# A change to a kernel

A Trainium2 kernel in raw Bass. Each change is traced through the code before it is run; then its result is given, and at the end why.

## The inputs

From the reference program:

~~~python
kernel_name = 'mk_vit_tower_postln_d1_tok_img256_r4_409163'
~~~

The reference program's inputs, by name, type and shape:

~~~text
x: float32 [8, 64, 128, 64]
L0_tok_W: float32 [64, 1152]
L0_ffn_router_w: float32 [8, 64]
L0_ffn_w1: float32 [8, 64, 64]
L0_ffn_b1: float32 [8, 64]
L0_ffn_w2: float32 [8, 64, 64]
L0_ffn_b2: float32 [8, 64]
~~~

## The kernel

This version passes the check below. Parts that the changes do not touch are left out, as marked.

~~~python
import math
from contextlib import ExitStack
import numpy as np
import concourse.bass as bass
from concourse import mybir
F32 = mybir.dt.float32
F16 = mybir.dt.float16
BF16 = mybir.dt.bfloat16
ALU = mybir.AluOpType
ACT = mybir.ActivationFunctionType
AX = mybir.AxisListType
B, C, T, V = 8, 64, 128, 64
PATCH, STRIDE = 16, 8
NP = (T + STRIDE - PATCH) // STRIDE + 1
NM = T // STRIDE
NF = 2 * (PATCH // 2 + 1)
FH = NF // 2
D = 64
E = 8
HALF = STRIDE // 2
BP = B // 2
NT = BP * NP
NTOK = 128 * NT
QC = 1024
NQ = NTOK // QC
PAIRS = NT // 2
BATCHES = ((0, 1), (1, 3), (3, 5), (5, 8))
BATCH_AT = (3, 12, 21)
EARLY = 2
BUSY_AHEAD, BUSY_BEHIND = 14, (4, 6)
LATE_SQUARES = {10: 6, 16: 7}
LATE_HIGHS = {12: 5, 22: 6, 30: 7}
LATE_NORMS = {12: 6, 18: 7}
NS = NQ * NT
NC = NQ * PAIRS
SLOT_BANK = (0, 2)
def slot_of(s):
    return s % 2
def sums_bank(q):
    return 4 + 2 * ((q + 1) % 2)
def sums_part_at(q):
    return 17 if q < NQ - 1 else 3
def batch_of(g):
    return [n for n, (a, b) in enumerate(BATCHES) if a <= g < b][0]
(SUM_HH, LEAST, INV_H, MINUS_MEAN, MEAN8, VAR_H, VAR_S, COV, SUM8, OF_H, OF_S, VAR_OUT, INV_OUT, KAPPA, SHARE, DEN,
 SUM_SS, SUM_HS, NORM, INV, ALPHA, ONE, TWO, VAR) = range(24)
ROWS = 24
NPAIR = E // 2
G = 8
NG = NT // G
TP = G // 2
HID = NPAIR * 128
BLK = TP * 128
PARTS = 3
STEPS = 12
PIECES = [(z, 0, TP) for z in range(NG - 1)] + [(NG - 1, 0, TP // 2), (NG - 1, TP // 2, TP)]
MASKS = 2 * PARTS
XR = 3
XLEN = NM * HALF * V
CONSTS = 128 + HALF * NF + E + D + 1 + G
LATE_CONSTS = MASKS + 128
# ... lines 62 to 91 left out
def tower(nc, x, W, router_w, w1, b1, w2, b2, consts, out):
    ctx = ExitStack()
    with ctx:
        def sb(name, shape, dt):
            return ctx.enter_context(nc.sbuf_tensor(name, shape, dt))
        def sem(name):
            return ctx.enter_context(nc.semaphore(name))
        cst = sb("cst", [128, CONSTS], F32)
        ident = cst[:, 0:128]
        dft = cst[:, 128:128 + HALF * NF].rearrange("p (s g) -> p s g", s=HALF)
        at = 128 + HALF * NF
# ... lines 103 to 105 left out
        minus_half = cst[:, at + D + 1:at + D + 1 + G]
        ident16 = sb("ident16", [128, 128], F16)
        sel = sb("sel", [128, HID], F16)
        cst2 = sb("cst2", [128, LATE_CONSTS], F32)
        part_mask, to_rows = cst2[:, 0:MASKS], cst2[0:E, MASKS:]
# ... lines 111 to 114 left out
        probs = ring[:, 0:8 * QC].rearrange("p (i q) -> p i q", i=8)
        probs_lo = ring[:, 8 * QC:12 * QC].bitcast(F16).rearrange("p (i q) -> p i q", i=8)
        sums = sb("sums", [128, B * (NM + 1) * V], F32)
        prod = sums[:, :].rearrange("p (b m c v) -> p b m c v", b=BP, m=NM + 1, c=2)
        outT = sums[:, 0:NTOK]
        big = sb("big", [128, NTOK], F32)
        hilo, lohi = (big[:, i * NTOK // 2:(i + 1) * NTOK // 2].bitcast(F16) for i in range(2))
        h = sb("h", [128, NT, D], F32)
        f = sb("f", [128, NT, D], F32)
        wraw = f[0:D, 0:NF, :]
        wdft = [h[:, NF * i:NF * i + NF, :].rearrange("p (r f) o -> p r f o", r=2) for i in range(2)]
        wsum = [h[:, 2 * NF + 14 * i:2 * NF + 14 * i + 14, :] for i in range(2)]
        fs = sb("fs", [128, NT, 2 * D], F16)
        sel_f = fs[:, 0:2 * HID // (2 * D), :].rearrange("p j o -> p (j o)").bitcast(F32)
        squares = sb("squares", [128, 2, G, D], F32)
# ... lines 130 to 135 left out
        w1s = sb("w1s", [128, HID], F32)
        routers = sb("routers", [128, 2 * E], F32)
        b2raw = sb("b2raw", [E, D], F32)
        b2f = sb("b2f", [128, 4, D], F32)
# ... lines 140 to 142 left out
        b1s = sb("b1s", [128, NPAIR], F32)
        hT = big[:, 0:NTOK // 2]
        comb = sb("comb", [128, 2, TP, 128], F16)
        combT = sb("combT", [128, 2, BLK], F16)
        late = ring[:, 0:15 * 512].rearrange("p (i t) -> p i t", t=512)
        hid, hidc, yT = late[:, 0:4], late[:, 4:8], late[:, 8:10]
        sq_o = late[:, 13, :].rearrange("p (j o) -> p j o", o=D)
        sq_s, by_s = squares[:, 0], squares[:, 1]
        sq_h = rtmp[:, 0:G, :].rearrange("p (j o) k -> p j (o k)", o=1)
        combine = comb.rearrange("p i j (n k) -> p i (j n) k", n=2)
        ps = ctx.enter_context(nc.psum_tensor("ps", [128, 4096], F32))
        def bank(i, n=1):
            return ps[:, 512 * i:512 * (i + n)]
        def pieces_of(z):
            return [w for w, piece in enumerate(PIECES) if piece[0] == z]
        def result_bank(w):
            return bank(7) if w == NG else bank(5)
        def part_bank(x, b):
            return bank(sums_bank(x) + b) if x < NQ - 1 else bank(5 + b)
        b2_rows = bank(6)[:, 256:256 + D]
        s_cst, s_self, s_wg, s_xe, s_w, s_w1r = (sem(n) for n in ("s_cst", "s_self", "s_wg", "s_xe", "s_w", "s_w1r"))
        s_xb = [sem(f"s_x{i}") for i in range(XR)]
# ... lines 165 to 172 left out
        (s_mean, s_hc, s_hcsq, s_vh, s_at, s_spc, s_spq, s_cr, s_vs, s_cov, s_den, s_n2, s_inv, s_var, s_istd, s_ab, s_scaled, s_of_s, s_ln,
         s_htr, s_htev, s_lg, s_gap, s_route, s_centred, s_tanh, s_comb, s_ctr, s_cev, s_up, s_gelu, s_ex, s_hw, s_dn, s_yev, s_y, s_z,
         s_osq, s_var2, s_istd2, s_fin, s_out) = (sem(n) for n in (
             "s_mean", "s_hc", "s_hcsq", "s_vh", "s_at", "s_spc", "s_spq", "s_cr", "s_vs", "s_cov", "s_den", "s_n2", "s_inv", "s_var",
             "s_istd", "s_ab", "s_scaled", "s_of_s", "s_ln", "s_htr", "s_htev", "s_lg", "s_gap", "s_route", "s_centred", "s_tanh",
             "s_comb", "s_ctr", "s_cev", "s_up", "s_gelu", "s_ex", "s_hw", "s_dn", "s_yev", "s_y", "s_z", "s_osq",
             "s_var2", "s_istd2", "s_fin", "s_out"))
        s_w2c, s_last = sem("s_w2c"), sem("s_last")
        s_ch = [sem(f"s_ch{i}") for i in range(3)]
        block = ctx.enter_context(nc.Block())
        def chained(eng, s, base=0):
            n = [0]
            def then(ins):
                n[0] += 1
                ins.then_inc(s, 1)
                eng.wait_ge(s, base + n[0])
            return then
# ... lines 190 to 192 left out
        def _(sp):
            sp.dma_start(wraw, W.rearrange("o (g c) -> o g c", c=C)).then_inc(s_wg, 16)
            def swapped(i):
                sp.wait_ge(s_hilo[i % 2], 16 * (i // 2 + 1))
                at = slice(1024 * i, 1024 * i + 1024)
                for rows in (0, 64):
                    sp.dma_start(lohi[64 - rows:128 - rows, at], hilo[rows:rows + 64, at]).then_inc(s_lohi[i % 2], 16)
            def transposed(i):
                sp.wait_ge(s_fs, i + 1)
                if i >= 1:
                    swapped(i - 1)
                if i >= 2:
                    sp.wait_ge(s_lohi[i % 2], 32 * (i // 2))
                sp.dma_start_transpose(hilo[:, 1024 * i:1024 * i + 1024].rearrange("p (j t) -> p j t", t=128),
                                       fs[:, G * i:G * i + G, :].rearrange("p j o -> p (j o)")).then_inc(s_hilo[i % 2], 16)
# ... lines 208 to 213 left out
            for half in range(2):
                rows = slice(64 * half, 64 * half + 64)
                sp.dma_start(w1s[rows].rearrange("p (e k) -> p e k", e=E),
                             w1.rearrange("e d k -> d e k")).then_inc(s_w, 16)
                with nc.allow_non_contiguous_dma(reason="512 floats"):
                    sp.dma_start(routers[rows, E * half:E * half + E], router_w.rearrange("e d -> d e")).then_inc(s_w, 16)
                sp.dma_start(w2s[rows], w2[half:E:2].rearrange("i k o -> k i o")).then_inc(s_w1r, 16)
                with nc.allow_non_contiguous_dma(reason="512 floats"):
                    sp.dma_start(b1s[rows], b1[half:E:2].rearrange("i k -> k i")).then_inc(s_w1r, 16)
            for i in range(NG):
                transposed(i)
            swapped(NG - 1)
            for w, (g, p0, p1) in enumerate(PIECES):
                if g < NG - 1:
                    sp.wait_ge(s_fin, w + 1)
                else:
                    sp.wait_ge(s_last, w - NG + 2)
                n0 = g * G % NP
# ... lines 232 to 236 left out
        def _(pool):
            pool.memset(routers[:, :], 0.0).then_inc(s_zero, 1)
            pool.memset(comb[:, :, :, :], 0.0).then_inc(s_zero, 1)
            pool.memset(halves_of[:, :], -0.5).then_inc(s_zero, 1)
            pool.wait_ge(s_xb[1], 16)
            pool.wait_ge(s_xc[1], 16)
            for half in range(2):
                rows = slice(64 * half, 64 * half + 64)
                pool.dma_start(xedge[rows], x[:, :, T - 1, :].rearrange("b c v -> c b v")).then_inc(s_xe, 16)
            pool.dma_start(b2raw[:, :], b2).then_inc(s_b2r, 16)
            pool.wait_ge(s_cst, 16)
            nc.gpsimd.tensor_copy(ident16[:, :], ident).then_inc(s_id16, 1)
            pool.wait_ge(s_self, 32)
            nc.gpsimd.tensor_copy(sel[:, :], sel_f).then_inc(s_id16, 1)
            gt, pool_ts = nc.gpsimd.tensor_tensor, nc.gpsimd.tensor_scalar
            def sl(n):
                return slice(n * G, n * G + G)
            def wide(v):
                return v.unsqueeze(2).to_broadcast([128, G, D])
# ... lines 256 to 263 left out
            def scalars(n):
                a, b = BATCHES[n]
                t = slice(a * G, b * G)
                def row(i):
                    return stat[:, i, t]
                halves = halves_of[:, t]
                pool.wait_ge(s_cov, b)
                pool.wait_ge(s_vh, min(b, NG))
                gt(row(SUM_SS), row(SUM8), row(SUM8), ALU.mult)
                gt(row(SUM_HS), row(SUM8), row(MEAN8), ALU.mult)
# ... lines 274 to 309 left out
            for w, (z, p0, p1) in enumerate(PIECES):
                t = slice(G * z + 2 * p0, G * z + 2 * p1)
                pool.wait_ge(s_var2, w + 1)
                then(pool_ts(stat[:, VAR_OUT, t], stat[:, VAR_OUT, t], 1.0 / D, 1e-5, ALU.mult, ALU.add))
                gt(stat[:, INV_OUT, t], stat[:, VAR_OUT, t], minus_half[:, 0:2 * (p1 - p0)], ALU.pow).then_inc(s_istd2, 1)
                if z < NG - 1:
                    pool.wait_ge(s_istd2, w + 1)
                    gt(h[:, t, :], h[:, t, :], wide(stat[:, INV_OUT, t]), ALU.mult).then_inc(s_fin, 1)
        @block.tensor
        def _(pe):
            mm = nc.tensor.matmul
            pe.wait_ge(s_cst, 16)
            pe.wait_ge(s_wg, 16)
            for g in range(NF):
                for rows in (0, 64):
                    last = mm(ps[rows:rows + 64, 2048 + D * g:2048 + D * g + D], wraw[:, g, :], ident[0:D, 0:D],
                              start=True, stop=True)
            last.then_inc(s_wfold, 1)
            def product(b, q, s):
                return mm(bank(2 * (b % 2) + q).rearrange("p (m v) -> p m v", v=V), weff[:, s, :],
                          xring[:, b % XR, 8 * q:8 * q + 8, s, :], start=(s == 0), stop=(s == HALF - 1))
            def loaded(b):
                pe.wait_ge(s_xb[b % XR], 16 * (b // XR + 1))
                pe.wait_ge(s_xc[b % XR], 16 * (b // XR + 1))
            def kept_busy(n):
                for i in range(n):
                    mm(bank(7)[:, 0:128], ident, ident, start=True, stop=True)
            def first_products():
                for b, s in ((0, 0), (0, 1), (0, 2), (1, 0), (1, 1), (1, 2), (0, 3), (1, 3)):
                    pe.wait_ge(s_weff, s + 1)
                    if s == 0:
                        loaded(b)
                    for q in range(2):
                        last = product(b, q, s)
                    if s == HALF - 1:
                        last.then_inc(s_prod, 1)
                    if b == 0 and s < 2:
                        kept_busy(BUSY_BEHIND[s])
            def products(b):
                loaded(b)
                pe.wait_ge(s_prodev, b - 1)
                for q in range(2):
                    for s in range(HALF):
                        last = product(b, q, s)
                last.then_inc(s_prod, 1)
            def tokens(i):
                bp, n0 = i // 2, 8 * (i % 2)
                pe.wait_ge(s_prodev, 2 * bp + 2)
                pe.wait_ge(s_padev, 1)
                pe.wait_ge(s_b2, 1)
                if i >= 2:
                    pe.wait_ge(s_h, i - 1)
                for k in range(8):
                    for s in range(2):
                        last = mm(bank(4 + i % 2 * 2 + s)[:, 64 * k:64 * k + 64],
                                  prod[64 * s:64 * s + 64, bp, n0 + k + s, :, :].rearrange("p c v -> p (c v)"),
                                  ident[64 * s:64 * s + 64, 64 * s:64 * s + 64], is_transpose=True, start=True, stop=True)
                last.then_inc(s_tr, 1)
            kept_busy(BUSY_AHEAD)
            first_products()
            pe.wait_ge(s_xe, 32)
            pe.wait_ge(s_wpad, 1)
            mm(bank(7).rearrange("p (b v) -> p b v", v=V), wpad[:, :], xedge[:, :, :],
               start=True, stop=True).then_inc(s_pad, 1)
            pe.wait_ge(s_self, 32)
            pe.wait_ge(s_b2r, 16)
            mm(b2_rows, to_rows, b2raw[:, :], start=True, stop=True).then_inc(s_b2c, 1)
            for b in range(2, B):
                products(b)
                if b % 2 == 0:
                    tokens(b - 2)
                    tokens(b - 1)
            highs = (hilo[0:64, :], lohi[64:128, :])
            lows = (lohi[0:64, :], hilo[64:128, :])
            def scores(s):
                k, q0 = s % NT, s // NT * QC
                if s >= 2:
                    pe.wait_ge(s_pr, s - 1)
                for of_k, of_q in ((highs, highs), (highs, lows), (lows, highs)):
                    for m in (0, 64):
                        for r in range(2):
                            last = mm(bank(SLOT_BANK[slot_of(s)] + r)[m:m + 64, :],
                                      of_k[r][:, 128 * k + m:128 * k + m + 64],
                                      of_q[r][:, q0 + 512 * r:q0 + 512 * r + 512],
                                      start=(of_k is highs and of_q is highs), stop=(of_k is lows),
                                      skip_group_check=True)
                last.then_inc(s_sc, 1)
            def high_sums(g, crossed):
                pe.wait_ge(s_pr, 4 * g + 4)
                q = 2 * g // PAIRS
                if g % (PAIRS // 2) == 0 and q >= 2 and not crossed:
                    pe.wait_ge(s_spc, 2 * q - 2)
                    pe.wait_ge(s_cr, 2 * q - 2)
                for s in range(4 * g, 4 * g + 4):
                    for m in (0, 64):
                        for r in range(2):
                            half = 1 - r if crossed else r
                            last = mm(bank(sums_bank(s // NT) + half)[m:m + 64, :], fs[64 * r:64 * r + 64, s % NT, m:m + 64],
                                      probs[64 * r:64 * r + 64, s % 8, :].bitcast(BF16)[:, 1024 * half + 1:
                                                                                       1024 * half + 1024:2],
                                      start=(s % NT == 0 and not crossed), stop=False, skip_group_check=True)
                last.then_inc(s_ph if crossed else s_straight, 1)
            def low_sums(g, crossed):
                pe.wait_ge(s_lo, 4 * g + 4)
                for c in (2 * g, 2 * g + 1):
                    for e in range(2):
                        s = 2 * c + e
                        for r in range(2):
                            half = 1 - r if crossed else r
                            last = mm(bank(sums_bank(s // NT) + half)[64 * e:64 * e + 64, :], fs[64 * r:64 * r + 64, s % NT, 0:64],
                                      probs_lo[64 * r:64 * r + 64, s % 8, 512 * half:512 * half + 512],
                                      start=False, stop=(s % NT >= NT - 2), skip_group_check=True)
                if not crossed:
                    last.then_inc(s_pv, 1)
            def sums_tokens(x, b):
                if b == 0:
                    pe.wait_ge(s_oev, x + 1)
                if x == NQ - 1:
                    pe.wait_ge(s_cev, 1)
                for k in range(4):
                    t = G * x + 4 * b + k
                    last = mm(part_bank(x, b)[:, (D + 1) * k:(D + 1) * (k + 1)], outT[:, 128 * t:128 * t + 128], centred_both,
                              start=True, stop=True)
                last.then_inc(s_at, 1)
            def token_transposes(y):
                pe.wait_ge(s_ln, y + 1)
                if y == 0:
                    pe.wait_ge(s_spc, 2 * NQ - 2)
                    pe.wait_ge(s_cr, 2 * NQ - 2)
                if y >= 1:
                    pe.wait_ge(s_centred, y)
                for p in range(TP):
                    last = mm(bank(7)[:, 128 * p:128 * p + 128],
                              h[:, G * y + 2 * p:G * y + 2 * p + 2, :].rearrange("p j o -> p (j o)"), ident,
                              is_transpose=True, start=True, stop=True)
                last.then_inc(s_htr, 1)
            def router_logits(y):
                pe.wait_ge(s_w, 64)
                pe.wait_ge(s_htev, y + 1)
                for p in range(TP):
                    last = mm(bank(7)[:, 2 * E * p:2 * E * p + 2 * E], hT[:, BLK * y + 128 * p:BLK * y + 128 * p + 128],
                              routers[:, :], start=True, stop=True)
                last.then_inc(s_lg, 1)
            def combine_transposes(y):
                pe.wait_ge(s_comb, y + 1)
                if y >= 1:
                    pe.wait_ge(s_cev, y)
                if y == 1:
                    pe.wait_ge(s_spc, 2 * NQ)
                    pe.wait_ge(s_cr, 2 * NQ)
                for p in range(TP):
                    last = mm(bank(6).bitcast(F16)[:, 128 * p:128 * p + 128], comb[:, y % 2, p, :],
                              ident16[:, :], is_transpose=True, start=True, stop=True)
                last.then_inc(s_ctr, 1)
            def up(u):
                y, i = u // NPAIR, u % NPAIR
                if u >= 1:
                    pe.wait_ge(s_gelu, 2 * u)
                for r in range(2):
                    rows = slice(64 * r, 64 * r + 64)
                    last = mm(bank(r), w1s[rows, 128 * i:128 * i + 128], hT[rows, BLK * y:BLK * y + BLK],
                              start=True, stop=True)
                last.then_inc(s_up, 1)
            def expand(u):
                y, i = u // NPAIR, u % NPAIR
                pe.wait_ge(s_cev, y + 1)
                if u >= 1:
                    pe.wait_ge(s_hw, 2 * u)
                for r in range(2):
                    rows = slice(64 * r, 64 * r + 64)
                    last = mm(bank(2 + r), sel[rows, 128 * i:128 * i + 128], combT[rows, y % 2, :], start=True, stop=True)
                last.then_inc(s_ex, 1)
            def beside(q, t):
                at = t - sums_part_at(q)
                if at == 0:
                    sums_tokens(q - 1, 0)
                if at == 3:
                    sums_tokens(q - 1, 1)
                if q == NQ - 1:
                    if t == 19:
                        token_transposes(0)
                    if t == 21:
                        router_logits(0)
                    if t == 30:
                        token_transposes(1)
                    if t == PAIRS - 1:
                        combine_transposes(0)
                        pe.wait_ge(s_pr, NQ * NT - 1)
                        up(0)
            pe.wait_ge(s_hilo[0], 16)
            pe.wait_ge(s_lohi[0], 32)
            pe.wait_ge(s_prodev, B - 1)
            scores(0)
            tokens(B - 2)
            tokens(B - 1)
            pe.wait_ge(s_prodev, B)
            for c in range(NC + 3):
                t = c % PAIRS
                crossed = c % 2 == 1
                of_high, of_low = c // 2 - 1, c // 2 - 1 if crossed else c // 2 - 2
                if c == NC + 1:
                    pe.wait_ge(s_pr, NS)
                    expand(0)
                if PAIRS < c <= NC:
                    beside((c - 1) // PAIRS, (c - 1) % PAIRS)
                if 0 < c < PAIRS and t % 4 == 0:
                    i = t // 4
                    pe.wait_ge(s_hilo[i % 2], 16 * (i // 2 + 1))
                    pe.wait_ge(s_lohi[i % 2], 32 * (i // 2 + 1))
                if 0 < c < NC:
                    scores(2 * c)
                if c < NC:
                    scores(2 * c + 1)
                if crossed and c >= 3:
                    pe.wait_ge(s_straight, c // 2)
                elif c >= 4:
                    pe.wait_ge(s_ph, c // 2 - 1)
                if c == 2:
                    pe.wait_ge(s_h, NG)
                if of_low >= 0:
                    low_sums(of_low, crossed)
                if 0 <= of_high < NC // 2:
                    high_sums(of_high, crossed)
            pe.wait_ge(s_w2c, 1)
            def down(u):
                y, i = u // NPAIR, u % NPAIR
                if u == 0:
                    pe.wait_ge(s_oev, NQ)
                if i == 0 and y >= 1:
                    pe.wait_ge(s_yev, y)
                pe.wait_ge(s_hw, 2 * u + 2)
                if i == 0:
                    for n in range(2):
                        mm(bank(4)[64 * n:64 * n + 64, :], b2s[:, n, :], combT[:, y % 2, :],
                           start=True, stop=False, skip_group_check=True)
                for n in range(2):
                    last = mm(bank(4)[64 * n:64 * n + 64, :], w2s[:, i, :], hidc[:, (2 * u + n) % 4, :],
                              start=False, stop=(i == NPAIR - 1), skip_group_check=True)
                last.then_inc(s_dn, 1)
            def result(w):
                z, p0, p1 = PIECES[w]
                pe.wait_ge(s_yev, w + 1)
                if w == NG:
                    pe.wait_ge(s_centred, NG)
                elif z >= 1:
                    pe.wait_ge(s_z, z)
                else:
                    pe.wait_ge(s_spc, 2 * NQ)
                    pe.wait_ge(s_cr, 2 * NQ)
                for p in range(p0, p1):
                    last = mm(result_bank(w)[:, 128 * p:128 * p + 128], yT[:, z % 2, 128 * p:128 * p + 128], ident,
                              is_transpose=True, start=True, stop=True)
                last.then_inc(s_y, 1)
            for g in range(NG + 1):
                for i in range(NPAIR):
                    u = NPAIR * g + i
                    if u == 0:
                        up(1)
                    if 2 <= u < NPAIR * NG:
                        up(u)
                    if 1 <= u < NPAIR * NG:
                        expand(u)
                    if 1 <= u <= NPAIR * NG:
                        down(u - 1)
                    if i == 0 and g + 1 < NG:
                        router_logits(g + 1)
                    if g == 0 and i < 2:
                        sums_tokens(NQ - 1, i)
                    if i == 1 and g >= 1:
                        for w in pieces_of(g - 1):
                            result(w)
                    if i == 2 and g + 2 < NG:
                        token_transposes(g + 2)
                    if i == 3 and g + 1 < NG:
                        combine_transposes(g + 1)
        @block.scalar
        def _(act):
            a = nc.scalar.activation
            act.dma_start(cst[:, :], consts[:, 0:CONSTS]).then_inc(s_cst, 16)
            def load(b):
                act.dma_start(xring[64:128, b % XR, :, :, :].rearrange("p m s v -> p m (s v)"),
                              x_h[b, 1]).then_inc(s_xc[b % XR], 16)
            for b in range(XR):
                load(b)
            act.dma_start(sel_f, consts[:, CONSTS:CONSTS + HID]).then_inc(s_self, 16)
            act.dma_start(cst2[:, :], consts[:, CONSTS + HID:]).then_inc(s_self, 16)
            act.wait_ge(s_cst, 16)
            a(rsmall[:, 7, 0:1], ident[:, 0:1], ACT.Copy)
            def h_squares(i):
                act.wait_ge(s_h, i + 1)
                if i >= 2:
                    act.wait_ge(s_ss, i - 1)
                a(squares[:, i % 2], h[:, G * i:G * i + G, :], ACT.Square).then_inc(s_sqf, 1)
            def high_of_f(i):
                act.wait_ge(s_f, i + 1)
                a(fs[:, G * i:G * i + G, 0:D], f[:, G * i:G * i + G, :], ACT.Copy).then_inc(s_fhi, 1)
            for b in range(B):
                act.wait_ge(s_prod, b + 1)
                if b + XR < B:
                    load(b + XR)
                a(prod[:, b // 2, 0:NM, b % 2, :], bank(2 * (b % 2), 2).rearrange("p (m v) -> p m v", v=V),
                  ACT.Copy).then_inc(s_prodev, 1)
                if b == 1:
                    act.wait_ge(s_pad, 1)
                    a(prod[:, :, NM, :, :], bank(7).rearrange("p (b c v) -> p b c v", c=2, v=V),
                      ACT.Copy).then_inc(s_padev, 1)
                if b >= 2 and b % 2 == 0:
                    h_squares(b - 2)
                    if b >= 3:
                        high_of_f(b - 3)
                    h_squares(b - 1)
                if b >= 3 and b % 2 == 1:
                    high_of_f(b - 3)
            def sl(n):
                return slice(n * G, n * G + G)
            def centred_squared(i):
                act.wait_ge(s_hc, i + 1)
                if i >= 1:
                    act.wait_ge(s_vh, i)
                a(sq_h, h[:, sl(i), :], ACT.Square).then_inc(s_hcsq, 1)
            def part(x, b):
                return part_bank(x, b)[:, 0:4 * (D + 1)].rearrange("p (k o) -> p k o", o=D + 1)[:, :, 0:D]
            def sums_copied(x, b):
                act.wait_ge(s_at, 2 * x + b + 1)
                if x == 0 and b == 0:
                    act.wait_ge(s_fs, NG)
                a(f[:, G * x + 4 * b:G * x + 4 * b + 4, :], part(x, b), ACT.Copy).then_inc(s_spc, 1)
            def sums_squared(x, b):
                if x == 0 and b == 0:
                    act.wait_ge(s_ss, NG)
                if x >= 1:
                    act.wait_ge(s_vs, x)
                act.wait_ge(s_spc, 2 * x + b + 1)
                t = slice(G * x + 4 * b, G * x + 4 * b + 4)
                a(sq_s[:, 4 * b:4 * b + 4, :], f[:, t, :], ACT.Square).then_inc(s_spq, 1)
            def sums_scaled(y, j0, j1):
                if j0 == 0:
                    act.wait_ge(s_ab, batch_of(y) + 1)
                    act.wait_ge(s_spc, 2 * y + 2)
                    act.wait_ge(s_cov, y + 1)
                for j in range(G * y + j0, G * y + j1):
                    last = a(f[:, j, :], f[:, j, :], ACT.Copy, scale=stat[:, OF_S, j:j + 1])
                if j1 == G:
                    last.then_inc(s_of_s, 1)
            def transposed_out(y):
                act.wait_ge(s_htr, y + 1)
                a(hT[:, BLK * y:BLK * y + BLK], bank(7), ACT.Copy).then_inc(s_htev, 1)
            def gap_tanh(q):
                act.wait_ge(s_gap, q + 1)
                if q >= 1:
                    act.wait_ge(s_route, STEPS * q)
                a(rsmall[:, 3, :], rsmall[:, 2, :], ACT.Tanh, scale=0.5)
                a(rsmall[:, 5, :], rsmall[:, 2, :], ACT.Tanh, scale=-0.5).then_inc(s_tanh, 1)
            def combine_out(g):
                act.wait_ge(s_ctr, g + 1)
                if g >= 2:
                    act.wait_ge(s_dn, 4 * (g - 1))
                a(combT[:, g % 2, :], bank(6).bitcast(F16)[:, 0:BLK], ACT.Copy).then_inc(s_cev, 1)
            def result_out(w):
                z, p0, p1 = PIECES[w]
                act.wait_ge(s_dn, 4 * z + 4)
                if z == 0:
                    act.wait_ge(s_ph, NC // 2)
                    act.wait_ge(s_lo, NS)
                if z >= 2:
                    act.wait_ge(s_y, z - 1)
                a(yT[:, z % 2, 128 * p0:128 * p1], bank(4)[:, 128 * p0:128 * p1], ACT.Copy).then_inc(s_yev, 1)
            def out_squares(w):
                z, p0, p1 = PIECES[w]
                act.wait_ge(s_z, w + 1)
                a(sq_o[:, 2 * p0:2 * p1, :], h[:, G * z + 2 * p0:G * z + 2 * p1, :], ACT.Square).then_inc(s_osq, 1)
            def gelu(u, r):
                act.wait_ge(s_up, u + 1)
                if u >= 2:
                    act.wait_ge(s_hw, 2 * u + r - 3)
                a(hid[:, (2 * u + r) % 4, :], bank(r), ACT.Gelu, bias=b1s[:, u % 4:u % 4 + 1]).then_inc(s_gelu, 1)
            def beside(q, t):
                if q <= NG // 2:
                    if t in (6, 13):
                        centred_squared(2 * q - 2 + t // 13)
                at = t - sums_part_at(q)
                if at in (1, 4):
                    sums_copied(q - 1, at // 4)
                if at in (2, 5):
                    sums_squared(q - 1, at // 4)
                if q == NQ - 1:
                    if 14 <= t <= 17:
                        sums_scaled(0, 2 * t - 28, 2 * t - 26)
                    if t == 20:
                        transposed_out(0)
                    if 24 <= t <= 27:
                        sums_scaled(1, 2 * t - 48, 2 * t - 46)
                    if t == 25:
                        gap_tanh(0)
                    if t == PAIRS - 1:
                        a(rsmall[:, 7, 0:1], ident[:, 0:1], ACT.Gelu)
                        combine_out(0)
            for s in range(NS):
                q, k = s // NT, s % NT
                if s in LATE_SQUARES:
                    h_squares(LATE_SQUARES[s])
                if s in LATE_HIGHS:
                    high_of_f(LATE_HIGHS[s])
                act.wait_ge(s_sc, s + 1)
                if s >= 8:
                    act.wait_ge(s_ph, s // 4 - 1)
                    act.wait_ge(s_lo, s - 7)
                a(probs[:, s % 8, :], bank(SLOT_BANK[slot_of(s)], 2), ACT.Exp,
                  accum_out=rowsum[:, s:s + 1]).then_inc(s_pr, 1)
                if q >= 1 and k % 2:
                    beside(q, k // 2)
            act.wait_ge(s_w1r, 64)
            act.wait_ge(s_ph, NC // 2 - 1)
            act.wait_ge(s_lo, NS - 4)
            for g in range(NG + 1):
                for i in range(NPAIR):
                    u, y, q, z = NPAIR * g + i, g + 2, g + 1, g - 1
                    if u < NPAIR * NG:
                        gelu(u, 0)
                        gelu(u, 1)
                    if u == 0:
                        transposed_out(1)
                    if i == 0 and z >= 0:
                        for w in pieces_of(z):
                            result_out(w)
                    if g == 0 and i in (1, 2):
                        sums_copied(NQ - 1, i - 1)
                        sums_squared(NQ - 1, i - 1)
                    if i < 2 and y < NG:
                        sums_scaled(y, 4 * i, 4 * i + 4)
                    if i == 2 and q < NG:
                        gap_tanh(q)
                    if i == 2 and y < NG:
                        transposed_out(y)
                    if i == 3 and q < NG:
                        combine_out(q)
                    if i == 3 and z >= NG - 2:
                        for w in pieces_of(z):
                            out_squares(w)
                    if i == 0 and 0 <= z - 1 < NG - 2:
                        for w in pieces_of(z - 1):
                            out_squares(w)
        @block.vector
        def _(dve):
            tt, ts, cp, red = nc.vector.tensor_tensor, nc.vector.tensor_scalar, nc.vector.tensor_copy, nc.vector.tensor_reduce
            stt = nc.vector.scalar_tensor_tensor
            def wide(v, n, d=D):
                return v.unsqueeze(2).to_broadcast([128, n, d])
            dve.wait_ge(s_wfold, 1)
            raw = ps[:, 2048:2048 + NF * D].rearrange("p (r f o) -> p r f o", r=2, o=D)
            def folded(ins, n):
                ins.then_inc(s_fold, 1)
                dve.wait_ge(s_fold, n)
            for s in range(HALF):
                taps = dft[:, s, :].rearrange("p (r f) -> p r f", r=2).unsqueeze(3).to_broadcast([128, 2, FH, D])
                w, v = wdft[s % 2], wsum[s % 2]
                folded(tt(w, raw, taps, ALU.mult), 5 * s + 1)
                folded(tt(v[:, 0:FH], w[:, 0], w[:, 1], ALU.add), 5 * s + 2)
                folded(tt(v[:, FH:FH + 4], v[:, 0:4], v[:, 4:8], ALU.add), 5 * s + 3)
                folded(tt(v[:, 0:2], v[:, FH:FH + 2], v[:, FH + 2:FH + 4], ALU.add), 5 * s + 4)
                folded(tt(v[:, 2], v[:, 0], v[:, 8], ALU.add), 5 * s + 5)
                tt(weff[:, s, 0:D], v[:, 2], v[:, 1], ALU.add)
                tt(weff[:, s, D:2 * D], v[:, 2], v[:, 1], ALU.subtract).then_inc(s_weff, 1)
            dve.wait_ge(s_weff, HALF)
            red(wpad[:, :], weff[:, :, :].rearrange("p s k -> p k s"), AX.X, ALU.add).then_inc(s_wpad, 1)
            then = chained(dve, s_ch[0])
            dve.wait_ge(s_self, 32)
            dve.wait_ge(s_b2c, 1)
            then(cp(b2f[:, 0, :], b2_rows))
            then(red(rsmall[:, 5, 0:1], b2f[:, 0, :], AX.X, ALU.add))
            then(ts(rsmall[:, 6, 0:1], rsmall[:, 5, 0:1], -1.0 / D, None, ALU.mult))
            then(ts(b2f[:, 0, :], b2f[:, 0, :], rsmall[:, 6, 0:1], None, ALU.add))
            for part in range(PARTS):
                then(cp(b2p[:, part, :], b2f[:, part, :]))
                if part + 1 < PARTS:
                    then(tt(b2f[:, part + 1, :], b2f[:, part, :], b2p[:, part, :], ALU.subtract))
            for n in range(2):
# ... lines 787 to 791 left out
            def tokens_out(i):
                dve.wait_ge(s_tr, i + 1)
                red(h[:, 8 * i:8 * i + 8, :], bank(4 + i % 2 * 2, 2).rearrange("p (s n o) -> p n o s", s=2, o=D),
                    AX.X, ALU.add).then_inc(s_h, 1)
            def norms(i):
                sl = slice(G * i, G * i + G)
                dve.wait_ge(s_sqf, i + 1)
                then(red(stat[:, SUM_HH, sl], squares[:, i % 2], AX.X, ALU.add))
                ts(stat[:, LEAST, sl], stat[:, SUM_HH, sl], 1e-24, None, ALU.max).then_inc(s_ss, 1)
# ... lines 801 to 805 left out
            def low_part(s):
                dve.wait_ge(s_pr, s + 1)
                if s >= 8:
                    dve.wait_ge(s_pv, s // 4 - 1)
                tt(probs_lo[:, s % 8, :], probs[:, s % 8, :], probs[:, s % 8, :].bitcast(BF16)[:, 1:2 * QC:2],
                   ALU.subtract).then_inc(s_lo, 1)
            def sums_out(q):
                dve.wait_ge(s_pv, (q + 1) * PAIRS // 2)
                cp(outT[:, q * QC:q * QC + QC], bank(sums_bank(q), 2)).then_inc(s_oev, 1)
            then = chained(dve, s_ch[1])
            def sl(n):
                return slice(n * G, n * G + G)
            def mean(i):
                if i == 0:
                    dve.wait_ge(s_f, NG)
                then(red(stat[:, SUM8, sl(i)], h[:, sl(i), :], AX.X, ALU.add))
                ts(stat[:, MEAN8, sl(i)], stat[:, SUM8, sl(i)], 8.0 / D, None, ALU.mult)
                ts(stat[:, MINUS_MEAN, sl(i)], stat[:, SUM8, sl(i)], -1.0 / D, None, ALU.mult).then_inc(s_mean, 1)
            def centred(i):
                dve.wait_ge(s_mean, i + 1)
                tt(h[:, sl(i), :], h[:, sl(i), :], wide(stat[:, MINUS_MEAN, sl(i)], G), ALU.add).then_inc(s_hc, 1)
            def token_variance(i):
                dve.wait_ge(s_hcsq, i + 1)
                red(stat[:, VAR_H, sl(i)], sq_h, AX.X, ALU.add).then_inc(s_vh, 1)
            def sums_crossed(x, b):
                t = slice(G * x + 4 * b, G * x + 4 * b + 4)
                dve.wait_ge(s_spc, 2 * x + b + 1)
                dve.wait_ge(s_hc, x + 1)
                if x >= 1:
                    dve.wait_ge(s_cov, x)
                part = part_bank(x, b)[:, 0:4 * (D + 1)].rearrange("p (k o) -> p k o", o=D + 1)
                cp(stat[:, SUM8, t].unsqueeze(2), part[:, :, D:D + 1])
                tt(by_s[:, 4 * b:4 * b + 4, :], h[:, t, :], f[:, t, :], ALU.mult).then_inc(s_cr, 1)
            def sums_variance(x):
                dve.wait_ge(s_spq, 2 * x + 2)
                red(stat[:, VAR_S, sl(x)], sq_s, AX.X, ALU.add).then_inc(s_vs, 1)
            def covariance(x):
                dve.wait_ge(s_cr, 2 * x + 2)
                red(stat[:, COV, sl(x)], by_s, AX.X, ALU.add).then_inc(s_cov, 1)
            def denominators(n):
                t = slice(BATCHES[n][0] * G, BATCHES[n][1] * G)
                then(red(stat[:, DEN, t], rowsum[:, :].rearrange("p (q k) -> p k q", q=NQ)[:, t, :], AX.X, ALU.add))
                nc.vector.reciprocal(stat[:, DEN, t], stat[:, DEN, t]).then_inc(s_den, 1)
            def scaled(y):
                dve.wait_ge(s_ab, batch_of(y) + 1)
                tt(h[:, sl(y), :], h[:, sl(y), :], wide(stat[:, OF_H, sl(y)], G), ALU.mult).then_inc(s_scaled, 1)
            def normed(y):
                dve.wait_ge(s_scaled, y + 1)
                dve.wait_ge(s_of_s, y + 1)
                tt(h[:, sl(y), :], h[:, sl(y), :], f[:, sl(y), :], ALU.add).then_inc(s_ln, 1)
            def w2_centred():
                dve.wait_ge(s_w1r, 64)
                then(red(rsmall[:, 5, 0:NPAIR], w2s[:, :, :], AX.X, ALU.add))
                then(ts(rsmall[:, 6, 0:NPAIR], rsmall[:, 5, 0:NPAIR], -1.0 / D, None, ALU.mult))
                tt(w2s[:, :, :], w2s[:, :, :], wide(rsmall[:, 6, 0:NPAIR], NPAIR), ALU.add).then_inc(s_w2c, 1)
            def final_variance(w):
                z, p0, p1 = PIECES[w]
                t = slice(G * z + 2 * p0, G * z + 2 * p1)
                dve.wait_ge(s_osq, w + 1)
                red(stat[:, VAR_OUT, t], sq_o[:, 2 * p0:2 * p1, :], AX.X, ALU.add).then_inc(s_var2, 1)
            def last_scaled(w):
                z, p0, p1 = PIECES[w]
                t = slice(G * z + 2 * p0, G * z + 2 * p1)
                dve.wait_ge(s_istd2, w + 1)
                tt(h[:, t, :], h[:, t, :], wide(stat[:, INV_OUT, t], 2 * (p1 - p0)), ALU.mult).then_inc(s_last, 1)
            def by_tile(v):
                return v.rearrange("p (t e) -> p t e", e=E)
            def R(i):
                return by_tile(rtmp[:, i, :])
            def of_tile(i):
                return wide(rsmall[:, i, :], G, E)
            numbers = enum.unsqueeze(1).to_broadcast([128, G, E])
            NEEDS = {1: 0, 2: 1, 3: 2, 4: 3, 5: 4, 6: 5, 7: 6, 8: 7, 9: 2, 10: 9, 11: 10, 12: 11}
            def logits_out(y):
                dve.wait_ge(s_lg, y + 1)
                logits = by_tile(bank(7)[:, 0:G * E])
                then(red(rsmall[:, 0, :], logits, AX.X, ALU.max))
                tt(R(0), logits, of_tile(0), ALU.subtract).then_inc(s_centred, 1)
            def route(y, step):
                copies = combine[:, y % 2, :, 0:2 * E * PARTS].rearrange("p j (c e) -> p j c e", e=2 * E)
                high, low = copies[:, :, :, 0:E], copies[:, :, :, E:2 * E]
                if step in NEEDS:
                    dve.wait_ge(s_route, STEPS * y + NEEDS[step] + 1)
                else:
                    dve.wait_ge(s_centred, y + 1)
                if step == 0:
                    stt(R(2), R(0), 0.0, numbers, ALU.is_equal, ALU.mult).then_inc(s_route, 1)
                if step == 1:
                    red(rsmall[:, 1, :], R(2), AX.X, ALU.min).then_inc(s_route, 1)
                if step == 2:
                    tt(R(3), numbers, of_tile(1), ALU.is_equal).then_inc(s_route, 1)
# ... lines 897 to 904 left out
                if step == 6:
                    red(rsmall[:, 4, :], R(6), AX.X, ALU.min).then_inc(s_route, 1)
                if step == 7:
                    tt(R(7), numbers, of_tile(4), ALU.is_equal).then_inc(s_route, 1)
# ... lines 909 to 921 left out
            def weigh(u, r):
                dve.wait_ge(s_gelu, 2 * u + r + 1)
                dve.wait_ge(s_ex, u + 1)
                if u >= 2:
                    dve.wait_ge(s_dn, u - 1)
                i = (2 * u + r) % 4
                tt(hidc[:, i, :], hid[:, i, :], bank(2 + r), ALU.mult).then_inc(s_hw, 1)
            def result_added(w):
                z, p0, p1 = PIECES[w]
                t = slice(G * z + 2 * p0, G * z + 2 * p1)
                dve.wait_ge(s_y, w + 1)
                stt(h[:, t, :], h[:, t, :], 2.0, result_bank(w)[:, 128 * p0:128 * p1].rearrange("p (j o) -> p j o", o=D),
                    ALU.mult, ALU.add).then_inc(s_z, 1)
            EARLY_STEPS = {22: (0,), 23: (1, 2), 24: (3, 4), 25: (5,), 26: (6, 7), 27: (8, 9, 10), 28: (11,), 29: (12,)}
            STEPS_OF = ((0, 1, 2, 3), (4, 5, 6), (7, 8, 9, 10, 11, 12), ())
# ... lines 937 to 978 left out
            for g in range(NG + 1):
                for i in range(NPAIR):
# ... lines 981 to 1002 left out
                    if i == 1 and y < NG:
                        normed(y)
                    if 0 <= z and i == (2 if z >= NG - 2 else 3):
                        for w in pieces_of(z):
                            result_added(w)
# ... lines 1008 to 1014 left out
_INS = ["x", "L0_tok_W", "L0_ffn_router_w", "L0_ffn_w1", "L0_ffn_b1", "L0_ffn_w2", "L0_ffn_b2"]
def kernel(**inputs):
# ... lines 1017 to 1022 left out
    for name in _INS:
        a = _np.ascontiguousarray(inputs[name])
        arrays[f"in_{name}_dram"] = a
        args.append(nc.dram_tensor(f"in_{name}_dram", a.shape, _mybir.dt.from_np(a.dtype), kind="ExternalInput").ap())
    c = constants()
    arrays["consts_dram"] = c
    args.append(nc.dram_tensor("consts_dram", c.shape, _mybir.dt.from_np(c.dtype), kind="ExternalInput").ap())
    args.append(nc.dram_tensor("out_dram", (B, V * NP, D), _mybir.dt.float32, kind="ExternalOutput").ap())
# ... lines 1031 to 1034 left out
~~~

## The check

Each version is built for the chip and then run in the instruction-level simulator with its race detector on. The run must end, and the outputs must be finite and agree with the reference within bounds. A version can fail by a data race, a semaphore race, a deadlock, NaN or inf, wrong values, a read of memory that it has not written, or a refusal by the build. The simulator fills memory that was never written with NaN and refuses most reads of bytes that still belong to an earlier tile. The race detector takes semaphore waits and drains, with what follows from them, as order. Queue order serves between TensorE's matmuls and transposes, except in the row-tile case below; on another engine it does not order a compute instruction's write after an earlier compute instruction's read, whatever the distance. It also counts as data races, when nothing orders them, two engines on one PSUM bank and 32-partition quadrant, reads included; two matmuls from different row tiles of one tiling mode into one bank and quadrant; and two Pool instructions in which different Q7 cores both read or both write the same 16 partitions, the cores being counted from each operand's start partition. A wait on an engine's compute instruction covers its earlier compute instructions. Most reads of SBUF or PSUM bytes last written under another tensor's name are refused, padding included.

## Change 1, to the kernel above

~~~diff
--- before.py
+++ after.py
@@ -438,7 +438,15 @@
                     pe.wait_ge(s_cr, 2 * NQ - 2)
                 if y >= 1:
                     pe.wait_ge(s_centred, y)
-                for p in range(TP):
+                if y >= 2:
+                    pe.wait_ge(s_cev, y - 1)
+                    for p in range(TP):
+                        for r in range(2):
+                            rows = slice(64 * r, 64 * r + 64)
+                            last = mm(bank(6 + r)[:, 64 * p:64 * p + 64],
+                                      h[rows, G * y + 2 * p:G * y + 2 * p + 2, :].rearrange("p j o -> p (j o)"),
+                                      ident[rows, rows], is_transpose=True, start=True, stop=True)
+                for p in range(TP if y < 2 else 0):
                     last = mm(bank(7)[:, 128 * p:128 * p + 128],
                               h[:, G * y + 2 * p:G * y + 2 * p + 2, :].rearrange("p j o -> p (j o)"), ident,
                               is_transpose=True, start=True, stop=True)
@@ -447,19 +455,24 @@
                 pe.wait_ge(s_w, 64)
                 pe.wait_ge(s_htev, y + 1)
                 for p in range(TP):
-                    last = mm(bank(7)[:, 2 * E * p:2 * E * p + 2 * E], hT[:, BLK * y + 128 * p:BLK * y + 128 * p + 128],
-                              routers[:, :], start=True, stop=True)
+                    for m in range(2):
+                        t = BLK * y + 128 * p + 64 * m
+                        last = mm(bank(7)[64 * m:64 * m + 64, 2 * E * p:2 * E * p + 2 * E], hT[:, t:t + 64],
+                                  routers[:, :], start=True, stop=True)
                 last.then_inc(s_lg, 1)
             def combine_transposes(y):
                 pe.wait_ge(s_comb, y + 1)
                 if y >= 1:
                     pe.wait_ge(s_cev, y)
+                if y >= 1:
+                    pe.wait_ge(s_htev, min(y + 2, NG))
                 if y == 1:
                     pe.wait_ge(s_spc, 2 * NQ)
                     pe.wait_ge(s_cr, 2 * NQ)
                 for p in range(TP):
-                    last = mm(bank(6).bitcast(F16)[:, 128 * p:128 * p + 128], comb[:, y % 2, p, :],
-                              ident16[:, :], is_transpose=True, start=True, stop=True)
+                    for m in range(2):
+                        last = mm(bank(6).bitcast(F16)[64 * m:64 * m + 64, 128 * p:128 * p + 128],
+                                  comb[:, y % 2, p, 64 * m:64 * m + 64], ident16[:, :], is_transpose=True, start=True, stop=True)
                 last.then_inc(s_ctr, 1)
             def up(u):
                 y, i = u // NPAIR, u % NPAIR
@@ -653,7 +666,11 @@
                     last.then_inc(s_of_s, 1)
             def transposed_out(y):
                 act.wait_ge(s_htr, y + 1)
-                a(hT[:, BLK * y:BLK * y + BLK], bank(7), ACT.Copy).then_inc(s_htev, 1)
+                if y < 2:
+                    a(hT[:, BLK * y:BLK * y + BLK], bank(7), ACT.Copy).then_inc(s_htev, 1)
+                else:
+                    a(hT[:, BLK * y:BLK * y + BLK].rearrange("p (k r t) -> p k r t", k=TP, r=2),
+                      bank(6, 2).rearrange("p (r k t) -> p k r t", r=2, t=64)[:, 0:TP], ACT.Copy).then_inc(s_htev, 1)
             def gap_tanh(q):
                 act.wait_ge(s_gap, q + 1)
                 if q >= 1:
~~~

### Trace

1. Hunks, in order. (a) `token_transposes(y)`: for y >= 2 it waits `s_cev >= y - 1` and issues eight half-height transposes, row tile r into bank 6+r, columns 64p..64p+63; y < 2 keeps the bank 7 form. (b) `router_logits`: each matmul is split into two of 64 output partitions in bank 7. (c) `combine_transposes`: for y >= 1 it waits `s_htev >= min(y + 2, NG)`, and each transpose is split into two 64-partition outputs in bank 6. (d) `transposed_out`: for y >= 2 one ScalarE copy reads banks 6 and 7 into `hT`. No buffer or semaphore name is new.

2. Constants. NP = 16, NT = 64, NTOK = 8192, NQ = 8, PAIRS = 32, NG = 8, TP = 4, BLK = 512, NS = 512, NC = 256. `sums_bank(7)` is 4, `sums_bank(6)` is 6. `part_bank(7, b)` is `bank(5 + b)`, so `part_bank(7, 1)` is bank 6.

3. Are the new transposes legal and correct in shape? The stationary operand is `h[rows, ...]`, [64, 128]; the moving one is `ident[rows, rows]`, [64, 64]; the output is [128, 64]. For r = 1 the identity block is rows 64..127 by columns 64..127, a true identity. Output column t holds row 64r + t of `h`. `tokens` uses the same operand form, fp32 throughout. Legal.

4. Do two row tiles share a bank? r = 0 goes only to bank 6 and r = 1 only to bank 7. The PSUM page of the Trainium skill says that different row tiles must not access one bank at the same time; here the banks differ. `up` and `expand` also use 64-row tiles, but in banks 0..3. Closed by `bank(6 + r)`.

5. Does `transposed_out` undo the layout? `bank(6, 2)` has 1024 columns, split as r = 2, k = 8, t = 64, permuted to p k r t; `[:, 0:TP]` then cuts k to 0..3. The source column is 512r + 64k + t, which is where transpose (k, r) wrote. The destination is BLK*y + 128k + 64r + t, the token order of the old copy. Values agree, and only written columns are read.

6. `router_logits`: for p = 3, m = 1, t = BLK*y + 448, the output is partitions 64..127, columns 48..63. The stationary operand is [128, 64] and K is 128. The two halves are different column tiles and quadrants, and no group accumulates, so the flag clearing harms nothing. `last` is the final matmul; the TensorE page has matmuls complete in program order, so `s_lg` covers all eight.

7. `combine_transposes`: `comb[:, y % 2, p, 64 * m:64 * m + 64]` is [128, 64], output [64, 128] F16 at an even start with unit step. Every pair fills an aligned word. The same bytes are written as before.

8. Deadlock through the new waits? For y = 1, PE at g = 0, i = 3 wants `s_htev >= 3`. ACT gives it at g = 0, i = 2 in `transposed_out(2)`, after `gap_tanh(1)`, whose logits come from PE `router_logits(1)` at i = 0, before the wait. `s_htr` 3 comes from PE i = 2, also earlier. A middle trip: `token_transposes(3)` at g = 1, i = 2 wants `s_cev >= 2`, from `combine_out(1)` on ACT at g = 0, i = 3. The last: `combine_transposes(7)` at g = 6 wants `s_htev` 8, from `transposed_out(7)` at g = 5. No cycle shows in these lines.

9. Bank 6 between transposes and combines: `token_transposes(3)` overwrites bank 6 after `combine_out(1)` has read it (`s_cev` 2). `combine_transposes(2)` at g = 1, i = 3 writes after `transposed_out(3)` (`s_htev` 4). Both directions have waits. Bank 7 keeps `s_centred >= y`, which covers the logits read.

10. Who else reads bank 6 before `token_transposes(2)`? PE at g = 0, i = 1 runs `sums_tokens(7, 1)`, writing bank 6 columns 0..259. The readers are ACT `sums_copied(7, 1)`, raising `s_spc` to 16, and DVE `sums_crossed(7, 1)`, which copies column D of each group and raises `s_cr` to 16. The new writer at g = 0, i = 2 covers bank 6 columns 0..255. Does it wait for those readers? Its waits are `s_ln >= 3`, `s_centred >= 2` and `s_cev >= 1`. The `s_spc`/`s_cr` wait is under `if y == 0` with 2*NQ - 2 = 14, which covers x = 6 only. The wait for 2*NQ = 16 stands in `combine_transposes(1)`, at i = 3, one trip later.

11. Can another wait imply it? `s_cev` 1 comes from `combine_out(0)` beside the last scores, long before. `s_centred` 2 belongs to `router_logits(1)`, issued at i = 0 before `sums_tokens(7, 0)`. `up(2)` needs `s_gelu` 4, met by ACT in i = 1. `expand(2)` and `down(1)` need `s_hw` 4, from `weigh(1, 1)`, which needs `s_gelu` 4.

12. Does `s_ln` 3 imply it? `normed(2)` needs `s_scaled` 3 and `s_of_s` 3. ACT raises `s_of_s` to 3 in `sums_scaled(2, 4, 8)` at i = 1; `sums_copied(7, 1)` follows at i = 2, after `gelu(2, 0)` and `gelu(2, 1)`. `s_ab` for block 2 is batch 1, which needs `s_cov` 3 only. So `normed`'s own waits give nothing about x = 7. The remaining route is DVE order: `normed(y)` stands at i = 1, and the calls of `sums_crossed(7, b)` are in the omitted lines. They would cover the hazard only if the b = 1 call, which waits `s_spc` 16 from ACT's i = 2, preceded `normed(2)` on DVE's i = 1 trip. The printed lines close nothing here.

13. Consequence: the PE write and the ACT read of bank 6 have no printed order, nor have the PE write and the DVE read. The detector counts two engines on one bank and quadrant as a data race; overwritten sums would come second. The old code first rewrote bank 6 in `combine_transposes(1)`, behind the explicit 16-count waits; the change puts a writer ahead of them.

14. Weighing: shapes, layout, tiling and progress hold. The one open fault is `token_transposes(2)` writing bank 6 while `sums_copied(7, 1)` and `sums_crossed(7, 1)` may still have to read it. Only the omitted DVE order could rescue it, and that would have DVE wait on a later ACT trip. The forecast is a data race on bank 6.

Verdict before the run: it fails with a data race (chance of passing: 23 in 100).

### Result

The version failed with a data race.

~~~text
PsumBankConflict: PSUM bank conflict (core 0): PE WRITE(ps) and the earlier Activation READ(ps) both use PSUM bank 6, partitions 0-31, and nothing orders them: the earlier instruction is Activation instruction #624 and engine PE is only synchronized with Activation instructions through #621.
Prior Instruction I-17367 : ACT Activation wait:S[s_at]>=16 out=[dt.float32@f_set+3840:[[4096, 128], [1, 256]]] in=[dt.float32@ps_set+3072:[[4096, 128], [65, 4], [1, 64]], 0, 1, 0] func=ActivationFunctionType.Copy  update:S[s_spc]++1
Current Instruction I-14538 :  PE Matmult wait:S[s_cev]>=1 out=[dt.float32@ps_set+3072:[[4096, 128], [1, 64]]] in=[dt.float32@cst_set:[[281, 64], [1, 64]], dt.float32@h_set+1024:[[4096, 64], [1, 128]]] start_tensor_calc=True stop_tensor_calc=True is_transpose=True tile_size=(64, 128) tile_position=(0, 0) 
~~~

## Trying a fix

Step 10 found it: PE #I-14538, waiting `s_cev` 1, is `token_transposes(2)`; Activation #I-17367, waiting `s_at` 16, is `sums_copied(7, 1)`, both in bank 6. A repair must keep block 2 off bank 6 until the 16-count waits in `combine_transposes(1)`; an earlier `s_cr` wait would rest on unprinted DVE order.

~~~diff
--- before.py
+++ after.py
@@ -439,5 +439,5 @@
                 if y >= 1:
                     pe.wait_ge(s_centred, y)
-                if y >= 2:
+                if y >= 3:
                     pe.wait_ge(s_cev, y - 1)
                     for p in range(TP):
@@ -447,5 +447,5 @@
                                       h[rows, G * y + 2 * p:G * y + 2 * p + 2, :].rearrange("p j o -> p (j o)"),
                                       ident[rows, rows], is_transpose=True, start=True, stop=True)
-                for p in range(TP if y < 2 else 0):
+                for p in range(TP if y < 3 else 0):
                     last = mm(bank(7)[:, 128 * p:128 * p + 128],
                               h[:, G * y + 2 * p:G * y + 2 * p + 2, :].rearrange("p j o -> p (j o)"), ident,
@@ -667,5 +667,5 @@
             def transposed_out(y):
                 act.wait_ge(s_htr, y + 1)
-                if y < 2:
+                if y < 3:
                     a(hT[:, BLK * y:BLK * y + BLK], bank(7), ACT.Copy).then_inc(s_htev, 1)
                 else:
~~~

Block 2 uses bank 7 as before the change, behind `s_centred` 2. The first row-tiled block is 3, after `combine_transposes(1)` has waited for `s_spc` and `s_cr` 16, so both readers of bank 6 are done. Writer and copy switch at the same block, and the order of waits gains no new edge. Blocks 3 to 7 keep the paired form. The remaining risk is a fault that the first one hid in the two-bank copy or the split matmuls. Chance of passing: 88 in 100.

The patched version passed the check.

The run confirms that the patch cures the race in the simulator; the patched version was not run on a chip. It gives up the row-tiled form for block 2, while blocks 3 to 7 keep it. "A repair must keep block 2 off bank 6" is too strong: 16-count waits before the write would order it too, with progress resting on unprinted DVE lines. The `s_htev` 3 wait in `combine_transposes(1)` now guards no bank 6 read. No hunk ran alone.

## Why change 1 failed

The deciding rule is in the check and on the Trainium skill's PSUM page alike: a TensorE write and a ScalarE read of one bank and quadrant need order. Before the change the next bank 6 write was `combine_transposes(1)`, behind `s_spc` and `s_cr` of 2*NQ. The page measures an error and wrong reads where the two overlap in time, so the missing order could show on a chip too.

The trace in hindsight. The trace's forecast was right. Steps 10 and 11 hold, and so does step 12's point that `s_ln` 3 does not reach ScalarE's i = 2 trip. Step 12 is false in "needs `s_cov` 3 only": `scalars(1)` also waits `s_vh` for min(3, 8) = 3, and its later lines are left out; the conclusion stands. Step 12 is also false in "give nothing about x = 7": ScalarE issues `sums_copied(7, 0)` before `sums_scaled(2, 4, 8)` on the i = 1 trip, so `s_of_s` 3 covers that read of bank 5, and of ScalarE's two x = 7 copies only `sums_copied(7, 1)` on bank 6 stays uncovered. Steps 12 and 14 left open whether the omitted DVE order could rescue the write; the message settles that it did not for the ScalarE read. The message does not name the DVE read in `sums_crossed(7, 1)`, but that read waits for `s_spc` 16, which `sums_copied(7, 1)` raises, so a PE write that is not ordered after the copy is not ordered after that read either; this was not run apart; in the patched version `s_cr` of 2*NQ in `combine_transposes(1)` covers it.

To carry over. When a PSUM write is moved into a bank that another stage borrows, find the last readers of that borrowing and check that those reads are ordered before the new first write, by waits on their counts or by what follows from other waits, and not only before a later write that used to come first.
